# Masked cross-attention block followed by a routed mixture-of-experts feed-forward layer

A Trainium2 kernel in raw Bass, and a series of changes to it. Each change is traced through the code, then its result is given.

The kernel processes 2048 tokens in four chunks of 512 columns, with one hand-written program per engine and only semaphores ordering one program against another. As attention ends, and while the small feed-forward and the routing of the last chunks are still being finished, it runs `N` = 72 expert steps listed in `STEPS`. For each step, `up` multiplies into `h_bank` and `u_bank`, `gate` and `gate_up` form the activation, `weigh` on GPSIMD scales it for the routed experts, and `down`, four steps later, accumulates into the chunk's PSUM bank `acc[c]`. Chunks 0 to 2 are copied out by `copy_out`, transposed back by `turn_out` and added to the residual by `add_out`. For chunk 3, `turn_last` puts the sum over its steps before 70 into `last_bank`, and `down_tokens` adds steps 70 and 71 directly in token order.

## The inputs

The reference program's inputs, by name, type and shape:

~~~text
x: float32 [32, 64, 128]
ctx_1024: float32 [32, 64, 128]
mask_BxS2_ff1: float32 [32, 64]
L0_xattn_Wq: float32 [8, 128, 128]
L0_xattn_Wk: float32 [8, 128, 128]
L0_xattn_Wv: float32 [8, 128, 128]
L0_xattn_Wo: float32 [1024, 128]
L0_xattn_W1: float32 [128, 256]
L0_xattn_b1: float32 [256]
L0_xattn_W2: float32 [256, 128]
L0_xattn_b2: float32 [128]
L0_xattn_gamma: float32 [2]
L0_xattn_beta: float32 [2]
L0_ffn_router_w: float32 [16, 128]
L0_ffn_bias: float32 [16]
L0_ffn_gate_w: float32 [16, 128, 128]
L0_ffn_up_w: float32 [16, 128, 128]
L0_ffn_down_w: float32 [16, 128, 128]
L0_ffn_sh_gate_w: float32 [128, 256]
L0_ffn_sh_up_w: float32 [128, 256]
L0_ffn_sh_down_w: float32 [256, 128]
~~~

## The kernel

This version passes the check below. Parts that the changes do not touch are left out, as marked.

~~~python
from contextlib import ExitStack
import concourse.bass as bass
import concourse.mybir as mybir
import numpy as np
F32 = mybir.dt.float32
F32R = mybir.dt.float32r
ALU = mybir.AluOpType
ACT = mybir.ActivationFunctionType
AX = mybir.AxisListType
P = 128
NB, SEQ = 32, 64
T = NB * SEQ
NT = T // P
CH = 4
TPC = NT // CH
CW = T // CH
BPC = NB // CH
NH = 8
HP = NH // 2
NF = 2
NSH = 2
NE = 16
NX = NSH + NE
NG, EPG = 4, 4
TOPK = 4
MARK, TAKEN = 3.0e38, -3.0e38
ROUTE_SCALE = 2.5
BIG = 1.0e30
EPS_IN, EPS_ATTN = 1e-5, 1e-14
SRING = 3
LAG = 4
SPLIT_FROM = 36
RING = 4
GU = 2 * P
VEC = 4 + P + NE
def build(nc, x, x_cols, ctx_in, mask_tok, mask_pairs, w_attn, w_gu, w_dn, small, w1, w2, vec, out):
    es = ExitStack()
    with es:
        def sb(name, shape, dt=F32):
            return es.enter_context(nc.sbuf_tensor(name, shape, dt))
        def sem(name):
            return es.enter_context(nc.semaphore(name))
        with ExitStack() as soft:
            def early(name, shape):
                return soft.enter_context(nc.sbuf_tensor(name, shape, F32))
# ... lines 46 to 101 left out
        BATCH_E = 6
# ... lines 103 to 105 left out
        HALF = T // 2
# ... lines 107 to 112 left out
        comb_dram = nc.dram_tensor("comb_dram", [2, NE, T // 2], F32, kind="Internal").ap()
        BATCH = [(0, NT // 2), (NT // 2, NT // 2)]
# ... lines 115 to 120 left out
        SCRATCH = 172 * (NT // 2)
        class Scratch:
            def __init__(self, b):
                self.n = n = BATCH[b][1]
                room, at = ((k_flat[0], BPC * CW - SCRATCH), (k_flat[1], 4 * CW))[b]
                def take(width):
                    nonlocal at
                    at += n * width
                    return room[:, at - n * width:at].rearrange("p (t e) -> p t e", e=width)
                self.score, self.biased, self.kept_score, self.m_tmp = (take(NE) for _ in range(4))
                self.choice, self.taken = (take(NE + 8 - TOPK) for _ in range(2))
# ... lines 132 to 135 left out
        bank = [es.enter_context(nc.psum_tensor(f"bank{i}", [P, CW], F32)) for i in range(8)]
        o_bank = bank[2:4]
        sc_bank, t_bank, av_bank, post_bank = bank[4], bank[5], bank[6], bank[7]
        acc = [bank[3], bank[6], bank[2], bank[7]]
        key_bank = bank[0:2]
        h_bank, u_bank = bank[0:2], bank[4:6]
        ld_x0, ld_x1, ld_x = sem("ld_x0"), sem("ld_x1"), sem("ld_x")
        ld_xt = [sem(f"ld_xt{i}") for i in range(3)]
# ... lines 144 to 146 left out
        ld_dn, ld_gu = sem("ld_dn"), sem("ld_gu")
        ld_w = [[sem(f"ld_w0{q}") for q in range(HP)], [sem(f"ld_w1{half}") for half in range(2)]]
        const_step, ident_done = sem("const_step"), sem("ident_done")
        mask_done, ctx_m_ready = sem("mask_done"), sem("ctx_m_ready")
# ... lines 151 to 166 left out
        sub_ready, exp_ready = sem("sub_ready"), sem("exp_ready")
        sum_ready, rsum_ready = sem("sum_ready"), sem("rsum_ready")
        prob_ready, t_full, prob_T_ready = sem("prob_ready"), sem("t_full"), sem("prob_T_ready")
        av_full, y_ready = sem("av_full"), sem("y_ready")
        post_full, post_free = sem("post_full"), sem("post_free")
        xm_full, mT_lo_ready = sem("xm_full"), sem("mT_lo_ready")
        logits_full, logits_ready = sem("logits_full"), sem("logits_ready")
        x1_b2_ready, x_beta_ready = sem("x1_b2_ready"), sem("x_beta_ready")
        mT_hi_ready, xm_T_ready = sem("mT_hi_ready"), sem("xm_T_ready")
        sigmoid_ready, route_step, route_done = sem("sigmoid_ready"), sem("route_step"), sem("route_done")
        comb_turned, comb_T_ready, comb_stored = sem("comb_turned"), sem("comb_T_ready"), sem("comb_stored")
        comb_loaded = [sem(f"comb_loaded{i}") for i in range(RING)]
        gu_hi_ready, gu_lo_ready = sem("gu_hi_ready"), sem("gu_lo_ready")
        dn_hi_ready, dn_lo_ready = sem("dn_hi_ready"), sem("dn_lo_ready")
        act_hi_ready, act_lo_ready = sem("act_hi_ready"), sem("act_lo_ready")
        h_full, u_full, down_full = sem("h_full"), sem("u_full"), sem("down_full")
        silu_ready, s_u_ready, weighed_ready = sem("silu_ready"), sem("s_u_ready"), sem("weighed_ready")
        acc_copied = [sem(f"acc_copied{i}") for i in range(CH)]
        last_full = sem("last_full")
        out_turned, out_ready, stored = sem("out_turned"), sem("out_ready"), sem("stored")
        fold_bank = [bank[6], bank[5], bank[2], bank[3], bank[2], bank[3]]
        def ctx_use(c):
            return c * (1 + HP) + 1
        def key_use(c, h):
            return ctx_use(c) + 1 + h // 2 if h % 2 == 0 else c * HP + h // 2 + 1
        def order(a, b):
            first = [(e, c) for c in (a, b) for e in range(NSH)]
            last = [(e, c) for c in (a, b) for e in (NX - 2, NX - 1)]
            return first + [(e, c) for e in range(NSH, NX - 2) for c in (a, b)] + last
        STEPS = order(0, 1) + order(2, 3)
        N = len(STEPS)
        per_half = N // 2
        def weighted(n):
            return STEPS[n][0] >= NSH
        def weighed_count(n):
            return sum(weighted(m) for m in range(n + 1))
        DN_PIECES = [(a, min(a + CW, NX * P)) for a in range(0, NX * P, CW)]
        SPLIT_TO = N - 3
        def split(n):
            return SPLIT_FROM <= n < SPLIT_TO
        def split_count(n):
            return n - SPLIT_FROM + 1
        def first_of(c):
            return STEPS.index((0, c))
        def last_of(c):
            return STEPS.index((NX - 1, c))
        def last_main(c):
            return max(n for n in range(N - 2) if STEPS[n][1] == c)
        def ring_use(e, half):
            return half * NE + e - NSH
        def ring_done(u):
            half, e = u // NE, u % NE + NSH
            return weighed_count(STEPS.index((e, 2 * half + 1)))
        SPLITS = [3, 4, 5, 7, 8, 9, 11, 12, 13]
        POSTS = 4
        def post_count(c, k):
            return c * POSTS + k
        last_bank = [acc[0], acc[1]]
        xm_bank = [post_bank, post_bank, bank[2], bank[2]]
        comb_bank = [bank[2], bank[2]]
        block = es.enter_context(nc.Block())
        @block.sync
        def _(sp):
            half_p = P // 2
            def context(a, b, ld):
                sp.dma_start(ctx_all[:, a * TPC:b * TPC, :], ctx_in[:, a * TPC:b * TPC, :]).then_inc(ld, 16)
            def swapped(a, b, ld):
                for r in range(2):
                    sp.dma_start(ctx_swap[r * half_p:(r + 1) * half_p, a * TPC:b * TPC, :],
                                 ctx_in[(1 - r) * half_p:(2 - r) * half_p, a * TPC:b * TPC, :]).then_inc(ld, 16)
            def rows(a, b, ld):
                sp.dma_start(x_all[:, a * TPC:b * TPC, :], x[:, a * TPC:b * TPC, :]).then_inc(ld, 16)
            sp.dma_start(mask_col[:], mask_tok).then_inc(ld_mask_col, 16)
            def columns(a, b, ld):
                sp.dma_start(x_T[:, a * CW:b * CW], x_cols[:, a * CW:b * CW]).then_inc(ld, 16)
            sp.wait_ge(ld_w[0][1], 16)
            rows(0, 1, ld_x0)
            context(1, 2, ld_c1)
            for r in range(2):
                sp.dma_start(mask_add[r * half_p:(r + 1) * half_p].rearrange("p t s -> p (t s)"),
                             mask_pairs[r].partition_broadcast(half_p)).then_inc(ld_mask, 16)
            for half in range(2):
                sp.dma_start(w_in[:, 1, half], w_attn[:, 1, half]).then_inc(ld_w[1][half], 16)
            swapped(0, 1, ld_swap0)
            rows(1, 2, ld_x1)
# ... lines 252 to 261 left out
            for i in range(NX // BATCH_E):
# ... lines 263 to 265 left out
                if i == 0:
                    sp.dma_start(dn, w_dn).then_inc(ld_dn, 16)
            def load_weights(u):
                if u >= RING:
                    sp.wait_ge(weighed_ready, ring_done(u - RING))
                sp.dma_start(comb[u % RING], comb_dram[u // NE, u % NE:u % NE + 1, :].rearrange("o t -> (o t)")
                             .partition_broadcast(P)).then_inc(comb_loaded[u % RING], 16)
            def store(c, half=None):
                first, count = (0, TPC) if half is None else (half * 2, 2)
                tiles = slice(c * TPC + first, c * TPC + first + count)
                sp.wait_ge(out_ready, c + 1 + (half or 0))
                sp.dma_start(out[:, tiles, :], x2[:, tiles, :]).then_inc(stored, 16)
            for b in range(2):
# ... lines 279 to 288 left out
            store(2)
            for half in range(2):
                store(CH - 1, half)
            sp.wait_ge(stored, 16 * (CH + 1))
        @block.gpsimd
        def _(pool):
            def inverse_root(n, c):
# ... lines 296 to 298 left out
                if n == 0:
                    now = slice(c * TPC, (c + 1) * TPC)
                    pool.tensor_tensor(rstd_in[:, now], var_in[:, now], neg_half[:], ALU.pow).then_inc(rstd_ready[n], 1)
                    return
                pool.tensor_tensor(rstd[n][:], var_eps[n][:], neg_half[:], ALU.pow).then_inc(rstd_step[n], 1)
# ... lines 304 to 306 left out
                if n == 2 and c < 2:
                    pool.tensor_scalar(rstd_g[n][:], rstd[n][:], gam[:, 1:2], None, ALU.mult).then_inc(rstd_ready[n], 1)
                    return
                if n < 3:
                    pool.tensor_scalar(rstd_g[n][:], rstd[n][:], gam[:, n - 1:n], None, ALU.mult).then_inc(rstd_step[n], 1)
                    pool.wait_ge(rstd_step[n], before + 2)
                by = rstd if n == 3 else rstd_g
                pool.tensor_tensor(shift[n][:], neg_mean[n][:], by[n][:], ALU.mult).then_inc(rstd_ready[n], 1)
            def subtract_max(n):
                i = n % SRING
                pool.wait_ge(max_ready, n + 1)
                pool.tensor_tensor(sc_m[i][:], sc_m[i][:], nmax[i][:].unsqueeze(2).to_broadcast([P, NH, SEQ]),
                                   ALU.add).then_inc(sub_ready, 1)
            def normalise_probs(n):
                i = n % SRING
                pool.wait_ge(rsum_ready, n + 1)
                if n >= 2:
                    pool.wait_ge(t_full, n - 1)
                pool.tensor_tensor(prob[n % 2][:], sc_m[i][:], rsum[i][:].unsqueeze(2).to_broadcast([P, NH, SEQ]),
                                   ALU.mult).then_inc(prob_ready, 1)
# ... lines 327 to 336 left out
            def bias_row_2():
                pool.wait_ge(ld_vec, 16)
                pool.tensor_scalar(b2_beta[:], b2_row, bet[:, 0:1], None, ALU.add).then_inc(b2_beta_ready, 1)
            def add_b2(c):
                pool.wait_ge(b2_beta_ready, 1)
                pool.wait_ge(norm_ready[1], c + 1)
                if c:
                    pool.wait_ge(norm_ready[2], c)
                pool.tensor_tensor(x1_b2[:], x1[:], b2_beta[:].unsqueeze(1).to_broadcast([P, TPC, P]),
                                   ALU.add).then_inc(x1_b2_ready, 1)
            def add_beta(c):
                if c == 0:
                    pool.wait_ge(ld_vec, 16)
                pool.wait_ge(var_ready[0], c + 1)
                now = x_all[:, c * TPC:(c + 1) * TPC, :]
                pool.tensor_scalar(now, now, bet[:, 1:2], None, ALU.add).then_inc(x_beta_ready, 1)
            def mask_rows():
                pool.wait_ge(ld_mask, 32)
                pool.tensor_scalar(mask_add[:], mask_add[:], -1.0, BIG, ALU.add, ALU.mult).then_inc(mask_done, 1)
            def group_order():
                pool.memset(lower[:], 1.0).then_inc(const_step, 1)
                pool.wait_ge(const_step, 3)
                pool.affine_select(out=lower[:], in_=lower[:], compare_op=ALU.is_ge, fill=0.0, base=-1,
                                   pattern=[[1, NG], [-1, NG]], channel_multiplier=0).then_inc(const_step, 1)
            pool.memset(ident[:], 1.0).then_inc(const_step, 1)
            pool.wait_ge(const_step, 1)
            pool.affine_select(out=ident[:], in_=ident[:], compare_op=ALU.is_equal, fill=0.0, base=0,
# ... lines 364 to 371 left out
            def split_lo(i):
                pool.wait_ge(gu_hi_ready, i + 1)
                at = 2 * i % BATCH_E
                pool.tensor_tensor(we_lo[:, 2 * i:2 * i + 2, :], stage[:, at:at + 2, :],
                                   we_hi[:, 2 * i:2 * i + 2, :].bitcast(F32), ALU.subtract).then_inc(gu_lo_ready, 1)
# ... lines 377 to 384 left out
            def weigh(n):
                e, c = STEPS[n]
                pool.wait_ge(s_u_ready, n + 1)
                pool.wait_ge(down_full, n - 3)
                u = ring_use(e, c // 2)
                pool.wait_ge(comb_loaded[u % RING], 16 * (u // RING + 1))
                pool.tensor_tensor(act[n % 4], s_u[n % 2], comb[u % RING][:, c % 2 * CW:(c % 2 + 1) * CW], ALU.mult
                                   ).then_inc(weighed_ready, 1)
            for m in range(NT):
                c, p = divmod(m, TPC)
# ... lines 395 to 433 left out
        def _(a):
            def quarter(q):
                pair = slice(q % 2 * 2, q % 2 * 2 + 2)
                a.dma_start(w_in[:, 0, q // 2, pair], w_attn[:, 0, q // 2, pair]).then_inc(ld_w[0][q], 16)
            a.dma_start(ctx_all[:, 0:TPC, :], ctx_in[:, 0:TPC, :]).then_inc(ld_c0, 16)
            a.dma_start(x_T[:, 0:CW], x_cols[:, 0:CW]).then_inc(ld_xt[0], 16)
            for q in range(HP):
                quarter(q)
            def cT_high(c):
                a.wait_ge(key_full[0], ctx_use(c))
                if c:
                    for h in range(NH - 2, NH):
                        a.wait_ge(key_full[h % 2], key_use(c - 1, h))
                a.copy(cT_hi, key_bank[0][:]).then_inc(cT_hi_ready, 1)
            def key(c, h):
                i = h % 2
                a.wait_ge(key_full[i], key_use(c, h))
                if c >= 2:
                    a.wait_ge(sc_full, 2 * (c - 1) * TPC)
                a.copy(k_T[c % 2][:, :, h, :], key_bank[i][:].rearrange("p (b s) -> p b s", s=SEQ)
                       ).then_inc(key_free[i], 1)
# ... lines 455 to 469 left out
            def tokens(t, c):
                return t[:, c * TPC:(c + 1) * TPC, :]
            def heads_out(n, j):
                if n >= 2:
                    a.wait_ge(av_full, n - 1)
                a.wait_ge(o_full[j], n + 1)
                a.copy(o_T[n % 2][:, j].rearrange("p h s -> p (h s)"), o_bank[j][:]).then_inc(o_taken[j], 1)
            def exponent(n):
                a.wait_ge(sub_ready, n + 1)
                i = n % SRING
                a.activation(sc_m[i][:], sc_m[i][:], ACT.Exp).then_inc(exp_ready, 1)
            def spread(n):
                a.wait_ge(t_full, n + 1)
                if n >= 2:
                    for j in range(2):
                        a.wait_ge(o_full[j], n - 1)
                a.copy(prob_T[n % 2][:].rearrange("p h b s -> p (h b s)"), t_bank[:]).then_inc(prob_T_ready, 1)
            def turn_x1(c):
                if c == 0:
                    a.wait_ge(ld_vec, 16)
                    a.wait_ge(ld_small, 16)
                a.wait_ge(post_full, c * POSTS + 1)
                a.activation(x1_T[:], post_bank[:], ACT.Identity, bias=bet[:, 0:1]).then_inc(post_free, 1)
            def hidden(c, j):
                a.wait_ge(post_full, c * POSTS + (2 + j))
                a.activation(hid[:, j, :], post_bank[:], ACT.Relu,
                             bias=small_T[:, NE + j:NE + j + 1]).then_inc(post_free, 1)
            def take_xm(c):
                a.wait_ge(xm_full, c + 1)
                if c:
                    a.wait_ge(mT_lo_ready, c)
                    a.wait_ge(logits_full, c)
                a.copy(xm_T[:], xm_bank[c][:]).then_inc(xm_T_ready, 1)
            def mT_high(c):
                a.wait_ge(xm_T_ready, c + 1)
                a.copy(mT_hi[:, bass.ts(c, CW)], xm_T[:]).then_inc(mT_hi_ready, 1)
            def fold_high(i):
                if i < HP:
                    a.wait_ge(qk_c_ready, i + 1)
                    a.copy(qk_hi[:, 2 * i:2 * i + 2, :].rearrange("p h d -> p (h d)"), qk_c[i % 2][:]).then_inc(fold_hi, 1)
                else:
                    a.wait_ge(fold_done, i + 1)
# ... lines 512 to 514 left out
            def router_sigmoid(b):
                t0, tn = BATCH[b]
                a.wait_ge(logits_ready, (t0 + tn) // TPC)
                if b == 0:
                    a.activation(scratch[b].score, logits[:, t0:t0 + tn, :], ACT.Exp, scale=-1.0).then_inc(sigmoid_ready, 1)
                else:
                    a.activation(scratch[b].score, logits[:, t0:t0 + tn, :], ACT.Sigmoid).then_inc(sigmoid_ready, 1)
            def split_hi(i):
                a.wait_ge(ld_gu, 16 * (2 * i // BATCH_E + 1))
                at = 2 * i % BATCH_E
                a.copy(we_hi[:, 2 * i:2 * i + 2, :], stage[:, at:at + 2, :]).then_inc(gu_hi_ready, 1)
            fold_high(0)
            fold_high(1)
# ... lines 528 to 578 left out
            def gate(n):
                a.wait_ge(h_full, n + 1)
                if n >= 2:
                    a.wait_ge(s_u_ready, n - 1)
                a.activation(silu[n % 2], h_bank[n % 2][:], ACT.Silu).then_inc(silu_ready, 1)
            def act_high(n):
                if weighted(n):
                    a.wait_ge(weighed_ready, weighed_count(n))
                else:
                    a.wait_ge(s_u_ready, n + 1)
                a.wait_ge(down_full, n - 3)
                a.copy(act_hi[n % LAG][:], act[n % 4]).then_inc(act_hi_ready, 1)
            def dn_high(i):
                lo, hi = DN_PIECES[i]
                if i == 0:
                    a.wait_ge(ld_dn, 16)
                    for h in range(2):
                        a.wait_ge(key_full[h], key_use(CH - 1, NH - 2 + h))
                a.copy(dn_hi[:, lo:hi], dn_flat[:, lo:hi]).then_inc(dn_hi_ready, 1)
            def copy_out(c):
                a.wait_ge(down_full, last_main(c) + 1)
                a.copy(acc_out[c], acc[c][:]).then_inc(acc_copied[c], 1)
            for i in range(len(DN_PIECES)):
                dn_high(i)
            for n in range(N):
                gate(n)
                for k in range(SPLIT_FROM, SPLIT_TO):
                    if k + (1 if k < 36 else 2) == n:
                        act_high(k)
                if n == 2:
                    normalise(2, CH - 2)
                if n == 3:
                    normalise(3, CH - 2)
                if n == 5:
                    take_xm(CH - 2)
                    mT_high(CH - 2)
                if n == 6:
                    normalise(1, CH - 1)
                if n == 7:
                    turn_x1(CH - 1)
                if n == 8:
                    hidden(CH - 1, 0)
                if n == 9:
                    hidden(CH - 1, 1)
                if n == 12:
                    normalise(2, CH - 1)
                if n == 15:
                    normalise(3, CH - 1)
                if n == 16:
                    take_xm(CH - 1)
                    mT_high(CH - 1)
                if n == 18:
                    router_sigmoid(1)
                if n == last_of(0) + LAG + 2:
                    copy_out(0)
                if n == last_of(1) + LAG + 2:
                    copy_out(1)
            copy_out(3)
            copy_out(2)
        @block.vector
        def _(v):
            def tokens(t, c):
                return t[:, c * TPC:(c + 1) * TPC, :]
            def statistics(n, c):
                if n == 0:
                    v.wait_ge((ld_x0, ld_x1, ld_x, ld_x)[c], 16)
                if c:
                    v.wait_ge(rstd_ready[n], c)
                if n == 1:
                    v.wait_ge(y_ready, (c + 1) * TPC)
                if n == 3:
                    v.wait_ge(x2_ready, c + 1)
                if n == 2:
                    v.wait_ge(post_free, post_count(c, POSTS))
                src = (tokens(x_all, c), tokens(y, c), z, tokens(x2, c))[n]
                for t in range(TPC):
                    last = v.bn_stats(stat[n][:, t, :], src[:, t, :])
                last.then_inc(stat_ready[n], 1)
# ... lines 657 to 660 left out
                v.wait_ge(mean_var_ready[n], c + 1)
                if n in (1, 3) or n == 2 and c >= 2:
                    v.tensor_scalar(neg_mean[n][:], mean_var[n][:, :, 0], -1.0, None, ALU.mult)
                into = var_in[:, c * TPC:(c + 1) * TPC] if n == 0 else var_eps[n][:]
                v.tensor_scalar(into, mean_var[n][:, :, 1], EPS_ATTN if n in (1, 2) else EPS_IN, None,
                                ALU.add).then_inc(var_ready[n], 1)
            def normalise(n, c):
                v.wait_ge(rstd_ready[n], c + 1)
                for t in range(TPC):
                    last = v.tensor_scalar(cen[n][:, t, :], z[:, t, :], mean_var[n][:, t, 0:1], rstd_g[n][:, t:t + 1],
                                           ALU.subtract, ALU.mult)
                last.then_inc(norm_ready[n], 1)
            def residual(c):
                v.wait_ge(norm_ready[2], c + 1)
                v.wait_ge(x_beta_ready, c + 1)
                v.tensor_tensor(tokens(x2, c), ffn_n[:], tokens(x_beta, c), ALU.add).then_inc(x2_ready, 1)
            def cT_low(c):
                v.wait_ge(cT_hi_ready, c + 1)
                v.tensor_tensor(cT_lo[:], key_bank[0][:], cT_hi.bitcast(F32), ALU.subtract).then_inc(key_free[0], 1)
# ... lines 680 to 691 left out
            def maximum(n):
                i = n % SRING
                v.wait_ge(sc_taken, n + 1)
                v.tensor_reduce(nmax[i][:], sc_m[i][:], AX.X, ALU.max, negate=True).then_inc(max_ready, 1)
            def sum_of_exp(n):
                i = n % SRING
                v.wait_ge(exp_ready, n + 1)
                v.tensor_reduce(esum[i][:], sc_m[i][:], AX.X, ALU.add).then_inc(sum_ready, 1)
                v.wait_ge(sum_ready, n + 1)
                v.reciprocal(rsum[i][:], esum[i][:]).then_inc(rsum_ready, 1)
            def add_ctx(n):
                v.wait_ge(av_full, n + 1)
                v.tensor_tensor(y[:, n, :], av_bank[:, 0:P], y[:, n, :], ALU.add).then_inc(y_ready, 1)
            def add_ffn(c):
                v.wait_ge(post_full, c * POSTS + 4)
                v.wait_ge(x1_b2_ready, c + 1)
                v.tensor_tensor(z[:], post_bank[:].rearrange("p (t d) -> p t d", d=P), x1_b2[:],
                                ALU.add).then_inc(post_free, 1)
            def mT_low(c):
                v.wait_ge(mT_hi_ready, c + 1)
                v.tensor_tensor(mT_lo[:, bass.ts(c, CW)], xm_T[:], mT_hi[:, bass.ts(c, CW)].bitcast(F32),
                                ALU.subtract).then_inc(mT_lo_ready, 1)
            def take_logits(c):
                v.wait_ge(logits_full, c + 1)
                v.tensor_copy(logits[:, bass.ts(c, TPC), :],
                              xm_bank[c][:].rearrange("p (t n) -> p t n", n=P)[:, :, 0:NE]).then_inc(logits_ready, 1)
            def fold_low(i):
                v.wait_ge(fold_hi, i + 1)
                dst, src = (w[:, 2 * i:2 * i + 2, :].rearrange("p h d -> p (h d)") for w in (qk_lo, qk_hi))
                v.tensor_tensor(dst, qk_c[i % 2][:], src.bitcast(F32), ALU.subtract).then_inc(fold_lo, 1)
# ... lines 722 to 744 left out
            def done(ins):
                steps[0] += 1
                ins.then_inc(route_step, 1)
                v.wait_ge(route_step, steps[0])
            def by_token(t, b, n):
                t0, tn = BATCH[b]
                return t[:, t0:t0 + tn].unsqueeze(2).to_broadcast([P, tn, n])
            def bias_scores(b):
                r = scratch[b]
                v.wait_ge(sigmoid_ready, b + 1)
                if b == 0:
                    done(v.tensor_scalar(r.m_tmp, r.score, 1.0, None, ALU.add))
                    done(v.reciprocal(r.score, r.m_tmp))
                v.memset(r.choice[:, :, NE:], MARK)
                done(v.tensor_tensor(r.biased, r.score, bias_row.unsqueeze(1).to_broadcast([P, r.n, NE]), ALU.add))
            def group_scores(b):
                r = scratch[b]
                s4 = r.biased.rearrange("p t (g n) -> p t g n", n=EPG)
                v.tensor_tensor(r.pair_sum[:, :, :, 0:3], s4[:, :, :, 0:3], s4[:, :, :, 1:4], ALU.add)
                v.tensor_tensor(r.pair_sum[:, :, :, 3:5], s4[:, :, :, 0:2], s4[:, :, :, 2:4], ALU.add)
                done(v.tensor_tensor(r.pair_sum[:, :, :, 5:6], s4[:, :, :, 0:1], s4[:, :, :, 3:4], ALU.add))
                done(v.tensor_reduce(r.g_score, r.pair_sum, AX.X, ALU.max))
# ... lines 767 to 785 left out
            def keep_experts(b):
                r = scratch[b]
                t0, tn = BATCH[b]
                for t in range(tn):
                    last = v.max(top8[:, t0 + t, :], r.choice[:, t, 0:NE])
                done(last)
                done(v.memset(top8[:, t0:t0 + tn, TOPK:], MARK))
# ... lines 793 to 795 left out
            def combine(b):
# ... lines 797 to 801 left out
                done(v.tensor_reduce(total, r.kept_score, AX.X, ALU.add))
                done(v.tensor_scalar(total, total, 1e-20, None, ALU.add))
                done(v.reciprocal(w_inv[:, t0:t0 + tn], total))
                v.scalar_tensor_tensor(comb_w[:, b].rearrange("p e t -> p t e"), r.kept_score, ROUTE_SCALE, by_token(w_inv, b, NE),
                                       ALU.mult, ALU.mult).then_inc(route_done, 1)
            def take_combine(b):
                rows = BATCH[b][1] * NE
                v.wait_ge(comb_turned, b + 1)
                v.tensor_copy(comb_T[0:rows, b, :], comb_bank[b][0:rows, 0:P]).then_inc(comb_T_ready, 1)
# ... lines 811 to 835 left out
            def gate_up(n):
                v.wait_ge(silu_ready, n + 1)
                v.wait_ge(u_full, n + 1)
                if weighted(n):
                    if n >= 2 and weighted(n - 2):
                        v.wait_ge(weighed_ready, weighed_count(n - 2))
                    into = s_u[n % 2]
                else:
                    if n >= 4:
                        v.wait_ge(down_full, n - 3)
                    into = act[n % 4]
                v.tensor_tensor(into, u_bank[n % 2][:], silu[n % 2], ALU.mult).then_inc(s_u_ready, 1)
            def act_low(n):
                v.wait_ge(act_hi_ready, split_count(n))
                v.wait_ge(down_full, n - 3)
                v.tensor_tensor(act_lo[n % LAG][:], act[n % 4], act_hi[n % LAG][:].bitcast(F32), ALU.subtract
                                ).then_inc(act_lo_ready, 1)
            def add_out(c, half=None):
                first, count = (0, TPC) if half is None else (half * 2, 2)
                held = acc[c] if half is None else last_bank[half]
                rows = x2[:, c * TPC + first:c * TPC + first + count, :]
                if half is None:
                    v.wait_ge(out_turned, c + 1)
                else:
                    v.wait_ge(last_full, half + 1)
                v.tensor_tensor(rows, held[:, first * P:(first + count) * P].rearrange("p (t d) -> p t d", d=P), rows,
                                ALU.add).then_inc(out_ready, 1)
            bias_scores(0)
            group_scores(0)
            add_ctx(NT - 3)
            keep_groups(0)
            add_ctx(NT - 2)
            keep_experts(0)
            combine(0)
            for n in range(N):
                gate_up(n)
                for k in range(SPLIT_FROM, SPLIT_TO):
                    if k + (1 if k < 36 else 2) == n:
                        act_low(k)
                if n == 0:
                    add_ctx(NT - 1)
                    add_ffn(CH - 2)
                if n == 1:
# ... lines 879 to 908 left out
                if n == 26:
                    take_combine(1)
                if n == last_of(0) + LAG + 4:
                    add_out(0)
                if n == last_of(1) + LAG + 4:
                    add_out(1)
            add_out(2)
# ... lines 916 to 918 left out
        def _(pe):
            def three(dst, w_hi, w_lo, m_hi, m_lo, start, stop):
                pe.matmul(dst, w_hi, m_hi, start=start, stop=False)
                pe.matmul(dst, w_hi, m_lo, start=False, stop=False)
                return pe.matmul(dst, w_lo, m_hi, start=False, stop=stop)
            def turn_ctx(c):
                if c:
                    pe.wait_ge(key_free[0], ctx_use(c) - 1)
                else:
                    pe.wait_ge(ident_done, 1)
                pe.wait_ge(ctx_m_ready, c + 1)
                for t in range(TPC):
                    last = pe.transpose(key_bank[0][:, t * P:(t + 1) * P], ctx_m[:, t, :], ident[:])
                last.then_inc(key_full[0], 1)
# ... lines 933 to 991 left out
            def post_bank_for(c, k):
                pe.wait_ge(post_free, post_count(c, k))
# ... lines 994 to 1002 left out
            def ffn_up(c, j):
                if c == 0 and j == 0:
                    pe.wait_ge(ld_ffn, 32)
                post_bank_for(c, 1 + j)
                pe.matmul(post_bank[:], w1_in[:, j * P:(j + 1) * P], x1_T[:],
                          start=True, stop=True).then_inc(post_full, 1)
# ... lines 1009 to 1015 left out
            def turn_xm(c):
# ... lines 1017 to 1023 left out
                for t in range(TPC):
                    last = pe.transpose(xm_bank[c][:, t * P:(t + 1) * P], xm[:, t, :], ident[:])
                last.then_inc(xm_full, 1)
            def route(c):
# ... lines 1028 to 1034 left out
            def fold(i, part):
                pe.wait_ge(ld_w[i][part], 16)
                if i == 0:
                    half, heads, a, b = part // 2, range(part % 2 * 2, part % 2 * 2 + 2), 1, 0
                    into = fold_bank[part]
                else:
                    pe.wait_ge(fold_lo, HP - 1 + part)
                    half, heads, a, b = part, range(HP), 0, 1
                    into = fold_bank[HP + part]
                for k, h in enumerate(heads):
                    last = pe.matmul(into[:, k * P:(k + 1) * P], w_in[:, i, half, h, a, :], w_in[:, i, half, h, b, :],
                                     start=True, stop=True)
                last.then_inc(fold_done, 1)
            def turn_combine(b):
# ... lines 1049 to 1054 left out
                pe.transpose(comb_bank[b][0:tn * NE, 0:P], comb_w[:, b].rearrange("p e t -> p (e t)"),
                             ident[:]).then_inc(comb_turned, 1)
            def up(n):
                e, c = STEPS[n]
                if n == 0:
                    pe.wait_ge(key_free[0], key_use(CH - 1, NH - 2))
                    pe.wait_ge(sc_taken, NT)
                if n == 1:
                    pe.wait_ge(key_free[1], key_use(CH - 1, NH - 1))
                    pe.wait_ge(prob_T_ready, NT)
                pe.wait_ge(gu_lo_ready, e // 2 + 1)
                pe.wait_ge(mT_lo_ready, c + 1)
                cols = slice(c * CW, (c + 1) * CW)
                if n >= 2:
                    pe.wait_ge(silu_ready, n - 1)
                three(h_bank[n % 2][:], we_hi[:, e, 0:P], we_lo[:, e, 0:P], mT_hi[:, cols], mT_lo[:, cols],
                      True, True).then_inc(h_full, 1)
                if n >= 2:
                    pe.wait_ge(s_u_ready, n - 1)
                three(u_bank[n % 2][:], we_hi[:, e, P:GU], we_lo[:, e, P:GU], mT_hi[:, cols], mT_lo[:, cols],
                      True, True).then_inc(u_full, 1)
            def down(n):
                e, c = STEPS[n]
                if n == 0:
                    pe.wait_ge(ld_dn, 16)
                if n == 0:
                    pe.wait_ge(o_taken[1], NT)
                if n == first_of(1):
                    pe.wait_ge(y_ready, NT)
                if n == first_of(2):
                    pe.wait_ge(comb_T_ready, 2)
                if n == first_of(3):
                    post_bank_for(CH - 1, POSTS)
                start, stop = n == first_of(c), n == last_main(c)
                if split(n):
                    pe.wait_ge(dn_lo_ready, e * P // CW + 1)
                    pe.wait_ge(act_lo_ready, split_count(n))
                    cols = slice(e * P, (e + 1) * P)
                    three(acc[c][:], dn_hi[:, cols], dn_lo[:, cols], act_hi[n % LAG][:], act_lo[n % LAG][:], start, stop
                          ).then_inc(down_full, 1)
                    return
                if weighted(n):
                    pe.wait_ge(weighed_ready, weighed_count(n))
                else:
                    pe.wait_ge(s_u_ready, n + 1)
                pe.matmul(acc[c][:], dn[:, e, :], act[n % 4], start=start, stop=stop).then_inc(down_full, 1)
            def turn_out(c):
                pe.wait_ge(acc_copied[c], 1)
                for t in range(TPC):
                    last = pe.transpose(acc[c][:, t * P:(t + 1) * P], acc_out[c][:, t * P:(t + 1) * P], ident[:])
                last.then_inc(out_turned, 1)
            def turn_last():
                pe.wait_ge(acc_copied[CH - 1], 1)
                pe.wait_ge(out_ready, 2)
                for t in range(TPC):
                    now = slice(t * P, (t + 1) * P)
                    pe.matmul(last_bank[t // 2][:, now], acc_out[CH - 1][:, now], ident[:], start=t % 2 == 0, stop=False)
            def down_tokens(n):
                pe.wait_ge(weighed_ready, weighed_count(n))
                for t in range(TPC):
                    now = slice(t * P, (t + 1) * P)
                    last = pe.matmul(last_bank[t // 2][:, now], act[n % 4][:, now], dn[:, STEPS[n][0], :],
                                     start=False, stop=n == N - 1 and t % 2 == 1)
                    if n == N - 1 and t % 2 == 1:
                        last.then_inc(last_full, 1)
            fold(0, 0)
            fold(0, 1)
            turn_ctx(0)
            fold(0, 2)
            fold(0, 3)
            for h in range(6):
                key(0, h)
            key(0, 6)
            key(0, 7)
            turn_ctx(1)
            for m in range(NT):
                c, p = divmod(m, TPC)
                ahead = c + 1 < CH
                scores(m)
                if ahead:
                    key(c + 1, 2 * p)
                if m == 0:
                    fold(1, 0)
# ... lines 1138 to 1173 left out
            for n in range(2, N):
# ... lines 1175 to 1183 left out
                    ffn_up(CH - 1, 0)
                if n == 10:
                    ffn_up(CH - 1, 1)
                if n == 12:
                    ffn_down(CH - 1)
                if n == 17:
                    turn_xm(CH - 1)
                if n == 18:
                    route(CH - 1)
                if n == 26:
                    turn_combine(1)
                if n == last_of(0) + LAG + 4:
                    turn_out(0)
                if n == last_of(1) + LAG + 4:
                    turn_out(1)
                up(n)
                if n >= LAG:
                    down(n - LAG)
            for n in range(N - LAG, N - 2):
                down(n)
            turn_last()
            turn_out(2)
            down_tokens(N - 2)
            down_tokens(N - 1)
def layout(x, ctx_1024, mask_BxS2_ff1, L0_xattn_Wq, L0_xattn_Wk, L0_xattn_Wv, L0_xattn_Wo, L0_xattn_W1, L0_xattn_b1,
           L0_xattn_W2, L0_xattn_b2, L0_xattn_gamma, L0_xattn_beta, L0_ffn_router_w, L0_ffn_bias, L0_ffn_gate_w,
           L0_ffn_up_w, L0_ffn_down_w, L0_ffn_sh_gate_w, L0_ffn_sh_up_w, L0_ffn_sh_down_w):
    def tiles(a):
        return np.asarray(a).reshape(NT, P, P).transpose(1, 0, 2)
    mask = np.asarray(mask_BxS2_ff1)
    wq, wk, wv = (np.asarray(w).transpose(2, 0, 1) for w in (L0_xattn_Wq, L0_xattn_Wk, L0_xattn_Wv))
    wo = np.asarray(L0_xattn_Wo).reshape(NH, P, P).transpose(1, 0, 2)
    pairs = [np.stack(two, axis=2).reshape(P, 2, HP, 2, P) for two in ((wq, wk), (wv, wo))]
    shared = [np.asarray(w).reshape(P, NSH, P) for w in (L0_ffn_sh_gate_w, L0_ffn_sh_up_w)]
    shared.append(np.asarray(L0_ffn_sh_down_w).reshape(NSH, P, P).transpose(1, 0, 2))
    routed = [np.asarray(w).transpose(1, 0, 2) for w in (L0_ffn_gate_w, L0_ffn_up_w, L0_ffn_down_w)]
    small = np.zeros((P, P), mask.dtype)
    small[:, 0:NE] = np.asarray(L0_ffn_router_w).T
    small[:, NE:NE + NF] = np.asarray(L0_xattn_b1).reshape(NF, P).T
    return dict(
        x=tiles(x), x_cols=np.asarray(x).reshape(T, P).T, ctx_in=tiles(ctx_1024), mask_tok=mask.reshape(NT, P).T,
        mask_pairs=mask.reshape(NT, 2, SEQ).transpose(1, 0, 2).reshape(2, NT * SEQ),
        w_attn=np.stack(pairs, axis=1),
        w_gu=np.concatenate([np.concatenate(shared[0:2], axis=2), np.concatenate(routed[0:2], axis=2)], axis=1),
        w_dn=np.concatenate([shared[2], routed[2]], axis=1),
        small=small, w1=np.asarray(L0_xattn_W1),
        w2=np.asarray(L0_xattn_W2).reshape(NF, P, P).transpose(1, 0, 2),
        vec=np.concatenate([np.asarray(a).reshape(-1) for a in (L0_xattn_gamma, L0_xattn_beta, L0_xattn_b2,
                                                               L0_ffn_bias)]))
def kernel(**inputs):
    import concourse.bacc as bacc
    from concourse.bass_utils import run_bass_kernel_spmd
    nc = bacc.Bacc("TRN2", target_bir_lowering=False, num_devices=1)
    arrays, args = {}, {}
    for name, laid in layout(**inputs).items():
        a = np.ascontiguousarray(laid)
        arrays[f"in_{name}"] = a
        args[name] = nc.dram_tensor(f"in_{name}", a.shape, mybir.dt.from_np(a.dtype), kind="ExternalInput").ap()
    out = nc.dram_tensor("out_x", (P, NT, P), F32, kind="ExternalOutput").ap()
    build(nc, out=out, **args)
    r = run_bass_kernel_spmd(nc, [arrays], core_ids=[0])
    return np.ascontiguousarray(r.results[0]["out_x"].transpose(1, 0, 2)).reshape(NB, SEQ, P)
~~~

## The check

Each version is built for the chip and then run in the instruction-level simulator with its race detector on. The run must end, and the outputs must be finite and agree with the reference within bounds. A version can fail by a data race (a PSUM bank conflict among them), a semaphore race, a deadlock, NaN or inf, wrong values, a read of memory that it has not written, or a refusal by the build. The simulator fills memory that was never written with NaN and refuses most reads of bytes that still belong to an earlier tile.

## Change 1, to the kernel above

~~~diff
--- before.py
+++ after.py
@@ -595,9 +595,9 @@
                     for h in range(2):
                         a.wait_ge(key_full[h], key_use(CH - 1, NH - 2 + h))
                 a.copy(dn_hi[:, lo:hi], dn_flat[:, lo:hi]).then_inc(dn_hi_ready, 1)
-            def copy_out(c):
-                a.wait_ge(down_full, last_main(c) + 1)
-                a.copy(acc_out[c], acc[c][:]).then_inc(acc_copied[c], 1)
+            def copy_out(c, cols=slice(0, CW)):
+                a.wait_ge(down_full, last_of(c) + 1)
+                a.copy(acc_out[c][:, cols], acc[c][:, cols]).then_inc(acc_copied[c], 1)
             for i in range(len(DN_PIECES)):
                 dn_high(i)
             for n in range(N):
~~~

`copy_out` gains a `cols` argument that defaults to the whole bank, and it now waits for `down_full` to reach `last_of(c) + 1` in place of `last_main(c) + 1`. Two things are to be checked: whether the slices `acc_out[c][:, cols]` and `acc[c][:, cols]` cover what `turn_out` and `turn_last` read, and whether `down_full` reaches the awaited count for every `c` that `copy_out` is called with.

`cols` defaults to `slice(0, CW)`, and `CW` is `T // CH` = 512. `turn_out` and `turn_last` read `TPC` = 4 tiles of 128 columns, also 512, so each `copy_out(c)` still copies all that they read.

`STEPS` has 72 entries, and `last_of` gives 33, 35, 69 and 71. For chunks 0 to 2 these equal `last_main`; for chunk 3 `last_main` was 67, so its wait rises from 68 to 72. `down` adds one to `down_full` per call. The loop calls `down(n - LAG)` for steps 0 to 67, and `for n in range(N - LAG, N - 2):` adds 68 and 69, which makes 70. Steps 70 and 71 go through `down_tokens`, which increments `last_full`.

The scalar engine meets `copy_out(3)` before `copy_out(2)` and stands at 70 against 72. `turn_last()` then waits for `acc_copied[CH - 1]` >= 1, with `turn_out(2)` behind it. `out_turned` stays at 2, `add_out(2)` needs 3, and `store(2)` waits for `out_ready` 3. Nothing behind `turn_last()` increments `down_full`, so the engines deadlock.

Verdict: it deadlocks.

Result: the version deadlocked.

~~~text
DeadlockException: Deadlock detected!
simulate(): machine quiescent with 10 timeline(s) still parked — deadlock:
  Core 0: ACT is stuck at I-1403 (TensorCopy, kernel.py:600): down_full (Sem208) is 70 and must be >= 72. Everything found on this core that adds to it has run; PE I-4119 (Matmult, kernel.py:1100) is the last in program order.
  Core 0: PL is stuck at I-4155 (EventSemaphore, just after kernel.py:391): barrier_Pool_Activation_PE_DVE_SP_gather (Sem96) is 0 and must be >= 4. ACT I-4146 (Drain, just after kernel.py:600) would add 1, but comes 3 instructions after I-1403, where ACT is stuck; 3 more instructions would add to it.
  Core 0: PE is stuck at I-4121 (EventSemaphore, just before kernel.py:1111): acc_copied3 (Sem215) is 0 and must be >= 1. ACT I-1403 (TensorCopy, kernel.py:600) would add 1, but ACT is stuck at it.
[cut]
~~~

## Change 2, to the kernel above

~~~diff
--- before.py
+++ after.py
@@ -182,7 +182,6 @@
         h_full, u_full, down_full = sem("h_full"), sem("u_full"), sem("down_full")
         silu_ready, s_u_ready, weighed_ready = sem("silu_ready"), sem("s_u_ready"), sem("weighed_ready")
         acc_copied = [sem(f"acc_copied{i}") for i in range(CH)]
-        last_full = sem("last_full")
         out_turned, out_ready, stored = sem("out_turned"), sem("out_ready"), sem("stored")
         fold_bank = [bank[6], bank[5], bank[2], bank[3], bank[2], bank[3]]
         def ctx_use(c):
@@ -210,8 +209,6 @@
             return STEPS.index((0, c))
         def last_of(c):
             return STEPS.index((NX - 1, c))
-        def last_main(c):
-            return max(n for n in range(N - 2) if STEPS[n][1] == c)
         def ring_use(e, half):
             return half * NE + e - NSH
         def ring_done(u):
@@ -221,7 +218,7 @@
         POSTS = 4
         def post_count(c, k):
             return c * POSTS + k
-        last_bank = [acc[0], acc[1]]
+        last_bank = [h_bank[0], u_bank[0]]
         xm_bank = [post_bank, post_bank, bank[2], bank[2]]
         comb_bank = [bank[2], bank[2]]
         block = es.enter_context(nc.Block())
@@ -595,9 +592,9 @@
                     for h in range(2):
                         a.wait_ge(key_full[h], key_use(CH - 1, NH - 2 + h))
                 a.copy(dn_hi[:, lo:hi], dn_flat[:, lo:hi]).then_inc(dn_hi_ready, 1)
-            def copy_out(c):
-                a.wait_ge(down_full, last_main(c) + 1)
-                a.copy(acc_out[c], acc[c][:]).then_inc(acc_copied[c], 1)
+            def copy_out(c, cols=slice(0, CW)):
+                a.wait_ge(down_full, last_of(c) + 1)
+                a.copy(acc_out[c][:, cols], acc[c][:, cols]).then_inc(acc_copied[c], 1)
             for i in range(len(DN_PIECES)):
                 dn_high(i)
             for n in range(N):
@@ -633,8 +630,9 @@
                     copy_out(0)
                 if n == last_of(1) + LAG + 2:
                     copy_out(1)
-            copy_out(3)
             copy_out(2)
+            copy_out(3, slice(0, CW // 2))
+            copy_out(3, slice(CW // 2, CW))
         @block.vector
         def _(v):
             def tokens(t, c):
@@ -854,10 +852,7 @@
                 first, count = (0, TPC) if half is None else (half * 2, 2)
                 held = acc[c] if half is None else last_bank[half]
                 rows = x2[:, c * TPC + first:c * TPC + first + count, :]
-                if half is None:
-                    v.wait_ge(out_turned, c + 1)
-                else:
-                    v.wait_ge(last_full, half + 1)
+                v.wait_ge(out_turned, c + 1 + (half or 0))
                 v.tensor_tensor(rows, held[:, first * P:(first + count) * P].rearrange("p (t d) -> p t d", d=P), rows,
                                 ALU.add).then_inc(out_ready, 1)
             bias_scores(0)
@@ -1085,7 +1080,7 @@
                     pe.wait_ge(comb_T_ready, 2)
                 if n == first_of(3):
                     post_bank_for(CH - 1, POSTS)
-                start, stop = n == first_of(c), n == last_main(c)
+                start, stop = n == first_of(c), n == last_of(c)
                 if split(n):
                     pe.wait_ge(dn_lo_ready, e * P // CW + 1)
                     pe.wait_ge(act_lo_ready, split_count(n))
@@ -1098,25 +1093,13 @@
                 else:
                     pe.wait_ge(s_u_ready, n + 1)
                 pe.matmul(acc[c][:], dn[:, e, :], act[n % 4], start=start, stop=stop).then_inc(down_full, 1)
-            def turn_out(c):
-                pe.wait_ge(acc_copied[c], 1)
-                for t in range(TPC):
-                    last = pe.transpose(acc[c][:, t * P:(t + 1) * P], acc_out[c][:, t * P:(t + 1) * P], ident[:])
+            def turn_out(c, half=None):
+                into = acc[c] if half is None else last_bank[half]
+                first, count = (0, TPC) if half is None else (half * 2, 2)
+                pe.wait_ge(acc_copied[c], 1 if half is None else half + 1)
+                for t in range(first, first + count):
+                    last = pe.transpose(into[:, t * P:(t + 1) * P], acc_out[c][:, t * P:(t + 1) * P], ident[:])
                 last.then_inc(out_turned, 1)
-            def turn_last():
-                pe.wait_ge(acc_copied[CH - 1], 1)
-                pe.wait_ge(out_ready, 2)
-                for t in range(TPC):
-                    now = slice(t * P, (t + 1) * P)
-                    pe.matmul(last_bank[t // 2][:, now], acc_out[CH - 1][:, now], ident[:], start=t % 2 == 0, stop=False)
-            def down_tokens(n):
-                pe.wait_ge(weighed_ready, weighed_count(n))
-                for t in range(TPC):
-                    now = slice(t * P, (t + 1) * P)
-                    last = pe.matmul(last_bank[t // 2][:, now], act[n % 4][:, now], dn[:, STEPS[n][0], :],
-                                     start=False, stop=n == N - 1 and t % 2 == 1)
-                    if n == N - 1 and t % 2 == 1:
-                        last.then_inc(last_full, 1)
             fold(0, 0)
             fold(0, 1)
             turn_ctx(0)
@@ -1199,12 +1182,12 @@
                 up(n)
                 if n >= LAG:
                     down(n - LAG)
-            for n in range(N - LAG, N - 2):
+            for n in range(N - LAG, N - 1):
                 down(n)
-            turn_last()
             turn_out(2)
-            down_tokens(N - 2)
-            down_tokens(N - 1)
+            down(N - 1)
+            turn_out(3, 0)
+            turn_out(3, 1)
 def layout(x, ctx_1024, mask_BxS2_ff1, L0_xattn_Wq, L0_xattn_Wk, L0_xattn_Wv, L0_xattn_Wo, L0_xattn_W1, L0_xattn_b1,
            L0_xattn_W2, L0_xattn_b2, L0_xattn_gamma, L0_xattn_beta, L0_ffn_router_w, L0_ffn_bias, L0_ffn_gate_w,
            L0_ffn_up_w, L0_ffn_down_w, L0_ffn_sh_gate_w, L0_ffn_sh_up_w, L0_ffn_sh_down_w):
~~~

The last two steps go through `down` into `acc[3]`, which is copied out and transposed in halves into `h_bank[0]` and `u_bank[0]`, replacing `turn_last` and `down_tokens`. Two things are to be checked: whether `gate` and `gate_up` have finished reading those banks before `turn_out(3, half)` writes them, and whether the `down_full`, `acc_copied` and `out_turned` counts match their waits in the new tail order.

`h_bank[0]` is `bank[0]` and `u_bank[0]` is `bank[4]`; step 70 is the last even step, so `gate(70)` and `gate_up(70)` are their last readers. `gate_up(71)` waits for `silu_ready` 72, one per `gate`, and `weigh(71)` waits for `s_u_ready` 72, one per `gate_up`. `down(71)` waits for `weighed_ready` at `weighed_count(71)` = 64, the number of weighted steps. Both reads are therefore over when `down(71)` runs, and `turn_out(3, 0)` and `turn_out(3, 1)` stand behind it.

In the tail, `down(68)` to `down(70)` bring `down_full` to 71. `copy_out(2)` needs 70 and comes first on the scalar engine, so `turn_out(2)` gets its `acc_copied[2]`. `down(71)` then makes 72, which both halves of `copy_out(3, ...)` await. They bring `acc_copied[3]` to 1 and 2, as `turn_out(3, half)` expects.

`out_turned` reaches 3 with chunk 2, then 4 and 5. `add_out` waits for `c + 1 + (half or 0)`, the same 3, 4 and 5, and reads the columns just written: 0 to 255 of `bank[0]`, 256 to 511 of `bank[4]`.

Verdict: it passes the check.

Result: the version passed the check.

## Change 3, on top of change 2

~~~diff
--- before.py
+++ after.py
@@ -1182,12 +1182,12 @@
                 up(n)
                 if n >= LAG:
                     down(n - LAG)
-            for n in range(N - LAG, N - 1):
+            for n in range(N - LAG, N - 2):
                 down(n)
+            turn_out(3)
+            down(N - 2)
             turn_out(2)
             down(N - 1)
-            turn_out(3, 0)
-            turn_out(3, 1)
 def layout(x, ctx_1024, mask_BxS2_ff1, L0_xattn_Wq, L0_xattn_Wk, L0_xattn_Wv, L0_xattn_Wo, L0_xattn_W1, L0_xattn_b1,
            L0_xattn_W2, L0_xattn_b2, L0_xattn_gamma, L0_xattn_beta, L0_ffn_router_w, L0_ffn_bias, L0_ffn_gate_w,
            L0_ffn_up_w, L0_ffn_down_w, L0_ffn_sh_gate_w, L0_ffn_sh_up_w, L0_ffn_sh_down_w):
~~~

The tail of the tensor engine's program now calls `turn_out(3)` once, without a half, before `down(N - 2)`, `turn_out(2)` and `down(N - 1)`. Two things are to be checked: whether the banks and `out_turned` counts that `add_out` expects are those the remaining `turn_out` calls supply, and whether `acc_copied[3]` can reach the count `turn_out(3)` awaits from the `down` calls issued before it.

`add_out(3, half)` waits for `out_turned` 4 and 5 and reads `last_bank[half]`, which is `h_bank[0]` or `u_bank[0]`. `turn_out(3)` has `half=None`, so it writes `acc[3]` and adds one. With chunks 0, 1 and 2 the total is 4, so a wait for 5 could not be met and the banks read would not be the banks written. This fault is real, but the tail stops before it.

`turn_out(3)` waits for `acc_copied[3]` >= 1. That increment comes from `copy_out(3, slice(0, CW // 2))`, which waits for `down_full` at `last_of(3) + 1` = 72. The `down` calls before it are steps 0 to 67 in the loop and 68 and 69 from `range(N - LAG, N - 2)`, 70 in all.

The circle closes. `copy_out(2)` passes at 70, then the scalar engine stands at 70 against 72. The missing two increments are `down(N - 2)` and `down(N - 1)`, both behind `turn_out(3)` on the tensor engine. `turn_out(2)` is behind it too, so `out_turned` stays at 2, `add_out(2)` waits for 3 and `store(2)` for `out_ready` 3.

Verdict: it deadlocks.

Result: the version deadlocked.

~~~text
DeadlockException: Deadlock detected!
simulate(): machine quiescent with 34 timeline(s) still parked — deadlock:
  core 0 I-1405: parked on SemWait { wait: SyncWait { sync_type: semaphore, id: 208, ant_name: Some("down_full"), wait_mode: sem_ge_imm, wait_value: Some(72), wait_reg: None }, receive_overhead_ns: 8 }
  core 0 I-1407: parked on DeviceAcquire { device: Engine { engine: Activation, component: WAIT_STAGE }, role: OTHER, parts: DeviceParts { mask: 65535, mode: 0 } }
  core 0 I-152: parked on SemWait { wait: SyncWait { sync_type: semaphore, id: 217, ant_name: Some("out_ready"), wait_mode: sem_ge_imm, wait_value: Some(3), wait_reg: None }, receive_overhead_ns: 0 }
[cut]
~~~

## Change 4, on top of change 2

~~~diff
--- before.py
+++ after.py
@@ -218,7 +218,7 @@
         POSTS = 4
         def post_count(c, k):
             return c * POSTS + k
-        last_bank = [h_bank[0], u_bank[0]]
+        last_bank = [acc[0], acc[1]]
         xm_bank = [post_bank, post_bank, bank[2], bank[2]]
         comb_bank = [bank[2], bank[2]]
         block = es.enter_context(nc.Block())
~~~

The two halves of the last chunk's transposed output go to `acc[0]` and `acc[1]` in place of `h_bank[0]` and `u_bank[0]`. Two things are to be checked: whether `add_out(0)` and `add_out(1)` are ordered before the writes of `turn_out(3, 0)` and `turn_out(3, 1)`, and whether the banks behind `acc[0]` and `acc[1]` have no other user from those writes until `add_out(3, half)` has read them.

The vector engine calls `add_out(0)` at n = 33 + 8 = 41 and `add_out(1)` at n = 43, both ahead of `gate_up(71)`. The Trainium skill, page "PSUM — Partial Sum Buffer", states that the VectorE queue is strict FIFO. `gate_up(71)` gives `s_u_ready` its 72nd increment, `weigh(71)` waits for 72, and `down(71)` waits for all 64 counts of `weighed_ready`. Both `turn_out(3, half)` calls follow `down(71)` and also wait for copies that need `down_full` 72. Both earlier reads therefore precede the writes.

`acc[0]` is `bank[3]` and `acc[1]` is `bank[6]`. `down(0)` waits for `o_taken[1]` at 16 and `down(2)` for `y_ready` at 16, which retires their attention use. Their chunks' last steps are 33 and 35. From step 36 every step belongs to chunk 2 or 3, accumulated in `bank[2]` and `bank[7]`, while `up` uses banks 0, 1, 4 and 5.

`add_out(3, 0)` reads `bank[3]` at `out_turned` 4 while the tensor engine may write `bank[6]`, a different bank; `add_out(3, 1)` waits for 5. Nothing stands behind `turn_out(3, 1)` on the tensor engine.

Verdict: it passes the check.

Result: the version passed the check.
